# A change to a kernel

A Trainium2 kernel in Tile for eight cores. Each change is traced through the code before it is run; then its result is given, and at the end why.

## The inputs

From the reference program:

~~~python
kernel_name = 'mk_seq_preln_d1_jaxref_r8_f2b9a6'
_drawn_inputs = setup_float32
def setup_float32(seed: int=0):
    np.random.seed(seed)
    _w = jnp.asarray
    def _L0_attn_setup():
        import jax, jax.numpy as jnp
        import numpy as np
        D_MODEL = 256
        N_HEADS = 16
        N_KV = 4
        GROUP = N_HEADS // N_KV
        D_K = D_MODEL // N_HEADS
        D_V = D_MODEL // N_KV
        THETA = 10000.0
        Q_DIM = N_HEADS * D_K
        K_DIM = N_KV * D_K
        V_DIM = N_KV * D_V
        def _apply_rope(t, sin, cos):
            half = t.shape[-1] // 2
            x1, x2 = (t[..., :half], t[..., half:])
            rot = jnp.concatenate([-x2, x1], axis=-1)
            return t * cos + rot * sin
        key = jax.random.key(0)
        k1, k2, k3 = jax.random.split(key, 3)
        x = jax.random.normal(k1, (2, 256, D_MODEL), dtype=jnp.float32)
        W_attn = jax.random.normal(k2, (D_MODEL, Q_DIM + K_DIM + V_DIM), dtype=jnp.float32) * 0.02
        W_out = jax.random.normal(k3, (N_HEADS * D_V, D_MODEL), dtype=jnp.float32) * 0.02
        b_out = jnp.zeros((D_MODEL,), dtype=jnp.float32)
        return {'x': x, 'W_attn': W_attn, 'W_out': W_out, 'b_out': b_out}
    _L0_attn_in = _L0_attn_setup()
    def _L0_ffn_setup():
        import jax, jax.numpy as jnp
        import numpy as np
        EPS = 1e-08
        def _quantize(w):
            gamma = jnp.mean(jnp.abs(w))
            return jnp.clip(jnp.round(w / (gamma + EPS)), -1.0, 1.0)
        def _bitlinear(x, w):
            return jnp.matmul(x, _quantize(w).T)
        key = jax.random.key(0)
        k1, k2, k3, k4 = jax.random.split(key, 4)
        d, h = (256, 704)
        x = jax.random.normal(k1, (4, 256, d), dtype=jnp.float32)
        w1 = jax.random.normal(k2, (h, d), dtype=jnp.float32)
        w2 = jax.random.normal(k3, (h, d), dtype=jnp.float32)
        w3 = jax.random.normal(k4, (d, h), dtype=jnp.float32)
        return {'x': x, 'w1': w1, 'w2': w2, 'w3': w3}
    _L0_ffn_in = _L0_ffn_setup()
    _d = {'L0_attn_x': _L0_attn_in['x'], 'L0_attn_W_attn': _L0_attn_in['W_attn'], 'L0_attn_W_out': _L0_attn_in['W_out'], 'L0_attn_b_out': _L0_attn_in['b_out'], 'L0_ffn_w1': _L0_ffn_in['w1'], 'L0_ffn_w2': _L0_ffn_in['w2'], 'L0_ffn_w3': _L0_ffn_in['w3']}
    _x0 = _d['L0_attn_x']
    _d['L0_attn_x'] = jax.random.normal(jax.random.fold_in(jax.random.key(0), 1), (1, 2048, 256), dtype=_x0.dtype)
    del _x0
    return _d
def setup_float32(seed=0):
    import zlib
    import numpy as np
    out = dict(_drawn_inputs(seed))
    spreads = {'L0_attn_b_out': (0.0, 0.304)}
    factors = {'L0_attn_W_attn': 6.77, 'L0_attn_W_out': 7.555}
    for name, (base, spread) in spreads.items():
        noise = np.random.default_rng([zlib.crc32(name.encode()), seed]).standard_normal(out[name].shape)
        drawn = base * np.exp(spread * noise) if base else spread * noise
        out[name] = jnp.asarray(drawn.astype(out[name].dtype))
    for name, factor in factors.items():
        out[name] = (out[name] * factor).astype(out[name].dtype)
    return out
def setup_inputs():
    return {k: jnp.asarray(v).astype(jnp.bfloat16) for k, v in setup_float32(0).items()}
~~~

## The kernel

This version passes the check below. Lines that stand in the diff are not repeated here, as marked.

~~~python
# ... lines 1 to 3 stand in the diff
F32 = mybir.dt.float32
BF16 = mybir.dt.bfloat16
F16 = mybir.dt.float16
ALU = mybir.AluOpType
ACTF = mybir.ActivationFunctionType
ENG = mybir.EngineType
D = 256
NH = 16
NG = 4
L = 2048
HID = 704
# ... lines 15 to 21 stand in the diff
        "L0_ffn_w1": (CORES, None),
        "L0_ffn_w2": (CORES, None),
        "L0_ffn_w3": (CORES, None),
    }
def _rope_table():
    inv = 1.0 / 10000.0 ** (np.arange(0, 16, 2, dtype=np.float32) / np.float32(16))
    fr = np.arange(L, dtype=np.float32)[:, None] * inv[None, :].astype(np.float32)
    s, c = np.sin(fr), np.cos(fr)
    return np.concatenate([c, c, -s, s], axis=1).astype(np.float32)
def _ap(view, offset, dims):
    return bass.AP(view.tensor, view.offset + offset, [list(view.ap[0])] + [list(d) for d in dims])
def kernel(tc, ins, outs):
    nc = tc.nc
    out = outs[0]
    x_d = ins["L0_attn_x"][0]
# ... lines 37 to 60 stand in the diff
        w2s = cp.tile([88, D], BF16, name="w2s")
        w3s = cp.tile([32, HID], BF16, name="w3s")
        xb = cp.tile([128, 2, D], F32, name="xb")
        nhalf = cp.tile([128, 1], F32, name="nhalf")
        onesf = cp.tile([128, 128], F32, name="onesf")
        send = [cp.tile([128, 384], BF16, name=f"send{t}") for t in range(2)]
# ... lines 67 to 119 stand in the diff
                rs = wk.tile([128, 1], F32, name="rs")
                nc.vector.bn_stats(out=st[:], in_=src)
                nc.vector.bn_aggr(out=mv[:], in_=st[:])
# ... lines 123 to 150 stand in the diff
                    nc.tensor.matmul(pqq, xT[:, k], wq, start=k == 0, stop=False, skip_group_check=True)
                    nc.tensor.matmul(
                        pq[:, 256:320], xT[:, k], wa[:, k, 256:320], start=False, stop=k == 1, skip_group_check=True
# ... lines 154 to 195 stand in the diff
            def compact():
                for i in range(1, 8):
                    for t in range(2):
                        src = recv[t][:, bass.ds(slots[i], 1)].rearrange("p r f -> p (r f)")
                        nc.vector.tensor_copy(out=kc[t][:, i], in_=src[:, 0:128].bitcast(F16))
# ... lines 201 to 212 stand in the diff
                        o = n * 176 + k * 88
                        nc.tensor.transpose(p[:, o : o + 88], w[:, k * 128 : (k + 1) * 128], ident[0:88, 0:88])
                for b in range(HB):
                    m = min(128, HID - b * 128)
                    o = 352 + b * 32
                    nc.tensor.transpose(p[0:m, o : o + 32], w3s[:, b * 128 : b * 128 + m], ident[0:32, 0:32])
                nc.vector.tensor_copy(out=wsend[:, 0:512], in_=p[:, 0:512])
                nc.vector.tensor_copy(out=wsend[0:64, 512:544], in_=p[0:64, 512:544])
                bcast(wrecv, wsend, 2)
            def weights_quant():
                tot = wk.tile([128, 3], F32, name="tot")
                nc.vector.tensor_reduce(
                    out=tot[:],
                    in_=wrecv[:, :, 544:550].bitcast(F32).rearrange("p r c -> p c r"),
# ... lines 227 to 234 stand in the diff
                nc.vector.tensor_scalar(out=th[:], in0=pg[:, 0:3], scalar1=0.5 * inv, scalar2=0.5e-8, op0=ALU.mult, op1=ALU.add)
                nc.vector.tensor_scalar(out=nth[:], in0=th[:], scalar1=-1.0, scalar2=None, op0=ALU.mult)
                def quant(dst, src, n):
                    shape = [128] + list(src.shape[1:])
                    neg = wk.tile([128, 8, 88], BF16, name="neg")
                    sz = int(np.prod(shape[1:]))
                    nv = neg[:].rearrange("p a b -> p (a b)")[:, 0:sz].rearrange("p (a b) -> p a b", b=shape[2])
                    nc.vector.tensor_scalar(out=nv, in0=src, scalar1=nth[:, n : n + 1], scalar2=None, op0=ALU.is_lt)
                    nc.vector.scalar_tensor_tensor(
                        out=dst, in0=src, scalar=th[:, n : n + 1], in1=nv, op0=ALU.is_gt, op1=ALU.subtract
                    )
                for n, dst in enumerate((w1q, w2q)):
# ... lines 247 to 336 stand in the diff
                for k in range(2):
                    nc.tensor.transpose(py[:, k], yn[:, k * 128 : (k + 1) * 128], identh[:])
# ... lines 339 to 359 stand in the diff
                        nc.scalar.activation(out=th[0:m, lo:hi], in_=pf[0:m, lo:hi], func=ACTF.Tanh, scale=0.5)
                        nc.vector.scalar_tensor_tensor(
                            out=hid[0:m, 2 * pr + lo : 2 * pr + hi],
                            in0=th[0:m, lo:hi],
                            scalar=1.0,
                            in1=pf[0:m, 2 + lo : 2 + hi],
                            op0=ALU.add,
# ... lines 367 to 424 stand in the diff
~~~

## The check

Each version is built for the chip and then run in the instruction-level simulator with its race detector on. The run must end, and the outputs must be finite and agree with the reference within bounds. A version can fail by a data race, a semaphore race, a deadlock, NaN or inf, wrong values, a read of memory that it has not written, or a refusal by the build. The simulator fills memory that was never written with NaN and refuses most reads of bytes that still belong to an earlier tile. Tile gives a tile its slot at its first write; tiles of one tag take their slots in the order in which the code first writes them, while other ready work may be reordered; a deadlock over slots is found when the kernel is built.

## Change 1, to the kernel above

~~~diff
--- before.py
+++ after.py
@@ -1,3 +1,4 @@
+from collections import deque
 import numpy as np
 import concourse.bass as bass
 from concourse import mybir
@@ -15,7 +16,6 @@
 NCORE = 8
 CORES = ("core_a", "core_b", "hbm")
 HB = 6
-BANKS = ((0, 6), (6, 12), (12, 16))
 def input_shard_spec():
     return {
         "L0_attn_x": (None, CORES, None),
@@ -37,24 +37,23 @@
     wa_d, wo_d, bo_d = ins["L0_attn_W_attn"], ins["L0_attn_W_out"], ins["L0_attn_b_out"]
     w1_d, w2_d, w3_d = ins["L0_ffn_w1"], ins["L0_ffn_w2"], ins["L0_ffn_w3"]
     rope_d = nc.inline_tensor(_rope_table(), name="rope_tab")
-    id_d = nc.inline_tensor(np.eye(128, dtype=np.float32), name="ident_tab")
+    id_d = nc.inline_tensor(np.eye(128, dtype=np.float16), name="ident_tab")
     pid_s = nc.sync.partition_id()
     pid_v = nc.vector.partition_id()
     slots = [None] + [nc.vector.snap((pid_v + i) % 8) for i in range(1, 8)]
     with (
         tc.sbuf_pool(name="const", bufs=1) as cp,
-        tc.sbuf_pool(name="pt", bufs=5) as ptp,
+        tc.sbuf_pool(name="pt", bufs=4) as ptp,
         tc.sbuf_pool(name="wk", bufs=2) as wk,
         tc.psum_pool(name="psS", bufs=2) as psS,
         tc.psum_pool(name="psA", bufs=1) as psA,
     ):
-        x_sb = cp.tile([128, 2, D], BF16, name="x_sb")
+        x_sb = [cp.tile([128, D], BF16, name=f"x_sb{t}") for t in range(2)]
         wa = cp.tile([128, 2, 576], BF16, name="wa")
         rope = cp.tile([128, 2, 32], F32, name="rope")
         ident = cp.tile([128, 128], BF16, name="ident")
         identh = cp.tile([128, 128], F16, name="identh")
         zero = cp.tile([128, 512], BF16, name="zero")
-        identf = cp.tile([128, 128], F32, name="identf")
         wo = cp.tile([128, 8, D], BF16, name="wo")
         bo = cp.tile([128, D], BF16, name="bo")
         w1s = cp.tile([88, D], BF16, name="w1s")
@@ -67,53 +66,56 @@
         recv = [cp.tile([128, 8, 384], BF16, name=f"recv{t}") for t in range(2)]
         kc = [cp.tile([128, 8, 128], F16, name=f"kc{t}") for t in range(2)]
         vc = [cp.tile([128, 8, 4, 65], BF16, name=f"vc{t}") for t in range(2)]
-        qz = [cp.tile([128, 4, 512], F16, name=f"qz{t}") for t in range(2)]
+        qz = [[cp.tile([128, 512], F16, name=f"qz{t}{g}") for g in range(4)] for t in range(2)]
+        own_p = {}
         wsend = cp.tile([128, 552], BF16, name="wsend")
         wrecv = cp.tile([128, 8, 552], BF16, name="wrecv")
         w1q = cp.tile([128, 2, HID], BF16, name="w1q")
         w2q = cp.tile([128, 2, HID], BF16, name="w2q")
         w3q = cp.tile([128, HB, D], BF16, name="w3q")
+        cT = [cp.tile([128, 8, 128], BF16, name=f"cT{t}") for t in range(2)]
         res = [cp.tile([128, D], BF16, name=f"res{t}") for t in range(2)]
         resr = [cp.tile([128, 8, D], BF16, name=f"resr{t}") for t in range(2)]
-        nc.sync.dma_start(out=x_sb[:], in_=x_d.rearrange("(t p) d -> p t d", p=128))
+        nc.sync.dma_start(out=x_sb[0][:], in_=x_d[0:128, :])
         nc.scalar.dma_start(out=wa[:], in_=wa_d[:, :].rearrange("(k p) n -> p k n", p=128))
-        nc.sync.dma_start(out=identf[:], in_=id_d[:, :])
+        nc.sync.dma_start(out=x_sb[1][:], in_=x_d[128:256, :])
+        nc.scalar.dma_start(out=identh[:], in_=id_d[:, :])
         nc.sync.dma_start(
             out=rope[:],
             in_=rope_d[:, :].rearrange("(r t p) c -> p r t c", p=128, t=2)[:, bass.ds(pid_s, 1)].rearrange("p r t c -> p (r t) c"),
         )
-        nc.scalar.dma_start(out=w1s[:], in_=w1_d[:, :])
+        nc.sync.dma_start(out=w1s[:], in_=w1_d[:, :])
         nc.sync.dma_start(out=w2s[:], in_=w2_d[:, :])
         nc.sync.dma_start(out=w3s[:], in_=w3_d[:, :])
         nc.sync.dma_start(out=bo[:], in_=bo_d[:].unsqueeze(0).to_broadcast([128, D]))
         nc.sync.dma_start(out=wo[:], in_=wo_d[:, :].rearrange("(b p) n -> p b n", p=128))
         rot = [[cp.tile([128, 640], F16, name=f"rot{t}{n}") for n in range(2)] for t in range(2)]
-        for t in range(2):
-            for n in range(2):
-                nc.gpsimd.memset(rot[t][n][:], 0.0)
-        nc.vector.memset(zero[:], 0.0)
-        for t in range(2):
-            nc.gpsimd.memset(qz[t][:].bitcast(F32), 0.0)
-        nc.vector.memset(nhalf[:], -0.5)
-        nc.vector.memset(onesf[:], 1.0)
-        nc.scalar.activation(out=wk.tile([128, 1], F32, name="warm")[:], in_=nhalf[:], func=ACTF.Exp)
-        for t in range(2):
-            nc.vector.memset(vc[t][:, :, :, 64:65], 1.0)
-        nc.vector.memset(wsend[:], 0.0)
-        nc.vector.tensor_copy(out=identh[:], in_=identf[:])
-        nc.vector.tensor_copy(out=ident[:], in_=identf[:])
+        for n in range(2):
+            nc.gpsimd.memset(rot[0][n][:].bitcast(F32), 0.0)
+        for g in range(4):
+            nc.gpsimd.memset(qz[0][g][:].bitcast(F32), 0.0)
         cc_ctx = tc.collective(
             replica_groups=[list(range(8))],
             shared_outs=[recv[0][:], recv[1][:], wrecv[:], resr[0][:], resr[1][:]],
             sems=5,
         )
-        with cc_ctx as cc, tc.manual_schedule(engines={ENG.PE, ENG.Activation}):
+        with cc_ctx as cc, tc.manual_schedule(engines={ENG.PE, ENG.Activation, ENG.DVE}):
+            nc.vector.memset(zero[:], 0.0)
+            nc.vector.memset(nhalf[:], -0.5)
+            nc.scalar.activation(out=wk.tile([128, 1], F32, name="warm")[:], in_=nhalf[:], func=ACTF.Exp)
+            nc.vector.memset(onesf[:], 1.0)
+            for t in range(2):
+                nc.vector.memset(vc[t][:, :, :, 64:65], 1.0)
             def bcast(dst, src, k):
                 inc = cc.remote_dma_broadcast_einops(
                     dst[:].bitcast(mybir.dt.uint16), src[:].bitcast(mybir.dt.uint16), remote_sem=cc.sems[k], repeat="R p f -> S p R f"
                 )
                 cc.wait_inc(cc.sems[k], inc, acquire=[dst[:]])
-            def layernorm_stats(src, nm):
+            def warm_pe(n):
+                w = psS.tile([128, 2, 512], F32, name="S")
+                for _ in range(n):
+                    nc.tensor.matmul(w[:, 0], zero[:, 0:128], zero[:], start=True, stop=True, skip_group_check=True)
+            def layernorm_stats(src):
                 st = wk.tile([128, 6], F32, name="st")
                 mv = wk.tile([128, 2], F32, name="mv")
                 ve = wk.tile([128, 1], F32, name="ve")
@@ -123,28 +125,23 @@
                 nc.vector.tensor_scalar(out=ve[:], in0=mv[:, 1:2], scalar1=1e-5, scalar2=None, op0=ALU.add)
                 nc.gpsimd.tensor_tensor(out=rs[:], in0=ve[:], in1=nhalf[:], op=ALU.pow)
                 return mv, rs
-            ln = []
-            xcs = []
-            for t in range(2):
-                mv, rs = layernorm_stats(x_sb[:, t], f"ln{t}")
+            rs_x = {}
+            def front_ln(t):
+                mv, rs_x[t] = layernorm_stats(x_sb[t][:])
                 xc = wk.tile([128, D], F16, name="xc")
-                nc.vector.tensor_scalar(out=xc[:], in0=x_sb[:, t], scalar1=mv[:, 0:1], scalar2=None, op0=ALU.subtract)
-                ln.append(rs)
-                xcs.append(xc)
-            def front_T(t):
-                p = psA.tile([128, 2, 128], F16, name="xT", tag="acc2" if t == 0 else "m")
+                nc.vector.tensor_scalar(out=xc[:], in0=x_sb[t][:], scalar1=mv[:, 0:1], scalar2=None, op0=ALU.subtract)
+                p = psA.tile([128, 2, 128], F16, name="xT", tag=("m", "po")[t])
                 for k in range(2):
-                    nc.tensor.transpose(p[:, k], xcs[t][:, k * 128 : (k + 1) * 128], identh[:])
+                    nc.tensor.transpose(p[:, k], xc[:, k * 128 : (k + 1) * 128], identh[:])
                 xT = wk.tile([128, 2, 128], F16, name="xTs")
-                nc.vector.tensor_copy(out=xT[:], in_=p[:])
-                return xT
+                return p, xT
             def front_qkv(t, xT):
                 if t == 0:
                     big = psS.tile([128, 2, 512], F32, name="S")
                     pq, pv = big[:, 0], big[:, 1]
                 else:
-                    pq = psA.tile([128, 512], F32, name="acc0")[:]
-                    pv = psA.tile([128, 512], F32, name="acc1")[:]
+                    pq = psA.tile([128, 512], F32, name="pq", tag="acc0")[:]
+                    pv = psA.tile([128, 512], F32, name="pv", tag="acc1")[:]
                 for k in range(2):
                     wq = wa[:, k, 0:256].rearrange("p (g j d) -> p j g d", g=4, j=4)
                     pqq = pq[:, 0:256].rearrange("p (j g d) -> p j g d", g=4, j=4)
@@ -154,42 +151,46 @@
                     )
                 for k in range(2):
                     nc.tensor.matmul(pv[:, 0:256], xT[:, k], wa[:, k, 320:576], start=k == 0, stop=k == 1)
-                rs = ln[t]
-                t1, t2 = rot[t]
-                qv = pq[:, 0:320].rearrange("p (h c) -> p h c", c=16)
-                t1v = t1[:].rearrange("p (h c) -> p h c", c=32)[:, :, 0:16]
-                t2v = t2[:].rearrange("p (h c) -> p h c", c=32)[:, :, 0:16]
-                cosb = rope[:, t, 0:16].unsqueeze(1).to_broadcast([128, 20, 16])
-                s0 = rope[:, t, 16:24].unsqueeze(1).to_broadcast([128, 20, 8])
-                s1 = rope[:, t, 24:32].unsqueeze(1).to_broadcast([128, 20, 8])
-                nc.vector.scalar_tensor_tensor(out=t1v, in0=qv, scalar=rs[:], in1=cosb, op0=ALU.mult, op1=ALU.mult)
-                nc.vector.scalar_tensor_tensor(out=t2v[:, :, 0:8], in0=qv[:, :, 8:16], scalar=rs[:], in1=s0, op0=ALU.mult, op1=ALU.mult)
-                nc.vector.scalar_tensor_tensor(out=t2v[:, :, 8:16], in0=qv[:, :, 0:8], scalar=rs[:], in1=s1, op0=ALU.mult, op1=ALU.mult)
-                if t == 0:
-                    nc.scalar.activation(out=send[t][:, 128:384], in_=pv[:, 0:256], func=ACTF.Copy, scale=rs[:])
-                else:
-                    nc.vector.tensor_scalar(out=send[t][:, 128:384], in0=pv[:, 0:256], scalar1=rs[:], scalar2=None, op0=ALU.mult)
-                return t1, t2
-            def front_rot(t, t1, t2):
-                if t == 0:
-                    big = psS.tile([128, 2, 512], F32, name="S")
-                    pq, pk = big[:, 0], big[:, 1, 0:128]
-                else:
-                    pq = psA.tile([128, 512], F32, name="acc2")[:]
-                    pk = psA.tile([128, 512], F32, name="m")[:, 0:128]
-                for n, tt in enumerate((t1, t2)):
-                    lk = tt[:, 512:640]
-                    nc.tensor.matmul(pk, lk, identh[:], start=n == 0, stop=n == 1)
-                nc.vector.tensor_copy(out=send[t][:, 0:128].bitcast(F16), in_=pk)
-                bcast(recv[t], send[t], t)
+                return pq, pv
+            def rope_part(t, pq, lo, hi):
+                n = hi - lo
+                rs = rs_x[t]
+                qv = pq[:, 16 * lo : 16 * hi].rearrange("p (h c) -> p h c", c=16)
+                t1v = rot[t][0][:, 32 * lo : 32 * hi].rearrange("p (h c) -> p h c", c=32)
+                t2v = rot[t][1][:, 32 * lo : 32 * hi].rearrange("p (h c) -> p h c", c=32)
+                cosb = rope[:, t, 0:16].unsqueeze(1).to_broadcast([128, n, 16])
+                s0 = rope[:, t, 16:24].unsqueeze(1).to_broadcast([128, n, 8])
+                s1 = rope[:, t, 24:32].unsqueeze(1).to_broadcast([128, n, 8])
+                nc.vector.scalar_tensor_tensor(
+                    out=t1v[:, :, 0:16], in0=qv, scalar=rs[:], in1=cosb, op0=ALU.mult, op1=ALU.mult
+                )
+                nc.vector.scalar_tensor_tensor(
+                    out=t2v[:, :, 0:8], in0=qv[:, :, 8:16], scalar=rs[:], in1=s0, op0=ALU.mult, op1=ALU.mult
+                )
+                nc.vector.scalar_tensor_tensor(
+                    out=t2v[:, :, 8:16], in0=qv[:, :, 0:8], scalar=rs[:], in1=s1, op0=ALU.mult, op1=ALU.mult
+                )
+            def rot_k(t):
+                pk = psA.tile([128, 512], F32, name="pk", tag="po")[:, 0:128]
+                for n in range(2):
+                    nc.tensor.matmul(pk, rot[t][n][:, 512:640], identh[:], start=n == 0, stop=n == 1)
+                return pk
+            def rot_q(t):
+                pqt = psA.tile([128, 512], F32, name="pqt", tag="m")[:]
                 for j in range(4):
-                    for n, tt in enumerate((t1, t2)):
-                        lq = tt[:, 128 * j : 128 * j + 128]
-                        nc.tensor.matmul(pq[:, j * 128 : (j + 1) * 128], lq, identh[:], start=n == 0, stop=n == 1)
-                for g in range(4):
-                    pr = slice(32 * g, 32 * g + 32)
-                    eng = nc.scalar.copy if (t == 0 and g % 2 == 0) else nc.vector.tensor_copy
-                    eng(out=qz[t][pr, g], in_=pq[pr, :])
+                    for n in range(2):
+                        nc.tensor.matmul(
+                            pqt[:, j * 128 : (j + 1) * 128],
+                            rot[t][n][:, 128 * j : 128 * j + 128],
+                            identh[:],
+                            start=n == 0,
+                            stop=n == 1,
+                        )
+                return pqt
+            def put_q(t, g, pqt, eng):
+                pr = slice(32 * g, 32 * g + 32)
+                eng(out=qz[t][g][pr, :], in_=pqt[pr, :])
+            def own_v(t):
                 nc.vector.tensor_copy(
                     out=vc[t][:, 0, :, 0:64], in_=send[t][:, 128:384].rearrange("p (g e) -> p g e", e=64)
                 )
@@ -201,12 +202,14 @@
                         nc.vector.tensor_copy(
                             out=vc[t][:, i, :, 0:64], in_=src[:, 128:384].rearrange("p (g e) -> p g e", e=64)
                         )
-            def weights_send():
+            def weights_sums():
+                nc.gpsimd.memset(wsend[:].bitcast(F32), 0.0)
                 sums = wsend[:, 544:550].bitcast(F32)
                 for n, (w, np_) in enumerate(((w1s, 88), (w2s, 88), (w3s, 32))):
                     nc.vector.tensor_reduce(
                         out=sums[0:np_, n : n + 1], in_=w[:], axis=mybir.AxisListType.X, op=ALU.add, apply_absolute_value=True
                     )
+            def weights_send():
                 p = psA.tile([128, 544], BF16, name="wT", tag="m")
                 for n, w in enumerate((w1s, w2s)):
                     for k in range(2):
@@ -227,8 +230,10 @@
                     axis=mybir.AxisListType.X,
                     op=ALU.add,
                 )
-                pg = psA.tile([128, 512], F32, name="m")
+                yield
+                pg = psA.tile([128, 512], F32, name="pg", tag="m")
                 nc.tensor.matmul(pg[:, 0:3], onesf[:], tot[:], start=True, stop=True)
+                yield True
                 th = wk.tile([128, 3], F32, name="th")
                 nth = wk.tile([128, 3], F32, name="nth")
                 inv = 1.0 / float(HID * D)
@@ -247,90 +252,111 @@
                     for k in range(2):
                         o = n * 176 + k * 88
                         quant(dst[:, k].rearrange("p (r i) -> p r i", i=88), wrecv[:, :, o : o + 88], n)
+                        yield
                 for b in range(HB):
                     o = 352 + b * 32
                     quant(w3q[:, b].rearrange("p (r i) -> p r i", i=32), wrecv[:, :, o : o + 32], 2)
+                    if b % 2:
+                        yield
                 for t in range(2):
-                    nc.gpsimd.tensor_tensor(out=xb[:, t], in0=x_sb[:, t], in1=bo[:], op=ALU.add)
+                    nc.gpsimd.tensor_tensor(out=xb[:, t], in0=x_sb[t][:], in1=bo[:], op=ALU.add)
             def emit_S(item):
-                ph, t, i, half = item
                 s = psS.tile([128, 2, 512], F32, name="S")
-                for gg in range(2):
-                    g = 2 * half + gg
-                    k = send[t][:, 0:128].bitcast(F16) if i == 0 else kc[t][:, i]
-                    nc.tensor.matmul(s[:, gg], k, qz[ph][:, g], start=True, stop=True)
+                if item[0] == "own":
+                    _, ph, t, half = item
+                    for gg in range(2):
+                        nc.tensor.matmul(
+                            s[:, gg], send[t][:, 0:128].bitcast(F16), qz[ph][2 * half + gg][:], start=True, stop=True
+                        )
+                else:
+                    _, ph, g, i = item
+                    for t in range(2):
+                        nc.tensor.matmul(s[:, t], kc[t][:, i], qz[ph][g][:], start=True, stop=True)
                 return s
             def emit_exp(item, s):
-                ph, t, i, half = item
-                if ph == 1 and i == 0:
-                    p = cp.tile([128, 1024], BF16, name=f"pB{t}{half}")
+                if item[0] == "own":
+                    p = cp.tile([128, 1024], BF16, name="own_p%d%d%d" % item[1:])
+                    own_p[item[1:]] = p
                 else:
                     p = ptp.tile([128, 1024], BF16, name="P")
                 nc.scalar.activation(out=p[:], in_=s[:].rearrange("p a b -> p (a b)"), func=ACTF.Exp, scale=0.25)
                 return p
             accs = {}
-            def get_acc(ph):
-                if ph not in accs:
-                    accs[ph] = [psA.tile([128, 512], F32, name=f"acc{b}") for b in range(3)]
-                return accs[ph]
-            def emit_PV(item, p):
-                ph, t, i, half = item
-                acc = get_acc(ph)
-                for hh in range(8):
-                    h = 8 * half + hh
-                    b = next(n for n, (lo, hi) in enumerate(BANKS) if lo <= h < hi)
-                    o = (h - BANKS[b][0]) * 65
-                    first = t == 0 and i == 0
-                    last = t == 1 and i == 7
+            def pv4(ph, g, p, off, t, i, last=False):
+                first = (ph, g) not in accs
+                if first:
+                    accs[ph, g] = psA.tile([128, 512], F32, name="acc", tag=f"acc{g % 2}")
+                for j in range(4):
                     nc.tensor.matmul(
-                        acc[b][:, o : o + 65],
-                        p[:, hh * 128 : (hh + 1) * 128],
-                        vc[t][:, i, h // 4, :],
-                        start=first and h == BANKS[b][0],
+                        accs[ph, g][:, j * 65 : j * 65 + 65],
+                        p[:, off + j * 128 : off + (j + 1) * 128],
+                        vc[t][:, i, g, :],
+                        start=first and j == 0,
                         stop=last,
                         skip_group_check=True,
                     )
-            def epilogue(ph):
-                tail = ph == 1
-                acc = get_acc(ph)
-                ctx = wk.tile([128, NH, 64], BF16, name="ctx")
-                rl = wk.tile([128, NH], F32, name="rl")
-                for b, (lo, hi) in enumerate(BANKS):
-                    n = hi - lo
-                    av = acc[b][:, 0 : n * 65].rearrange("p (h e) -> p h e", e=65)
-                    nc.vector.reciprocal(out=rl[:, lo:hi].unsqueeze(2), in_=av[:, :, 64:65])
-                    nc.vector.tensor_tensor(
-                        out=ctx[:, lo:hi],
-                        in0=av[:, :, 0:64],
-                        in1=rl[:, lo:hi].unsqueeze(2).to_broadcast([128, n, 64]),
-                        op=ALU.mult,
+            def pv_own(ph, g):
+                for t in range(2):
+                    pv4(ph, g, own_p[ph, t, g // 2], (g % 2) * 512, t, 0)
+            def pv_item(item, p):
+                _, ph, g, i = item
+                for t in range(2):
+                    pv4(ph, g, p, t * 512, t, i, last=i == 7)
+            po_t = {}
+            def group_ep(ph, g, tail=False):
+                av = accs[ph, g][:, 0:260].rearrange("p (h e) -> p h e", e=65)
+                rl = wk.tile([128, 4], F32, name="rl")
+                nc.vector.reciprocal(out=rl[:].unsqueeze(2), in_=av[:, :, 64:65])
+                ctx = [wk.tile([128, 2, 64], BF16, name=f"ctx{u}") for u in range(2)]
+                for u in range(2):
+                    if tail and u:
+                        for h in range(2):
+                            nc.scalar.activation(
+                                out=ctx[1][:, h], in_=av[:, 2 + h, 0:64], func=ACTF.Copy, scale=rl[:, 2 + h : 3 + h]
+                            )
+                    else:
+                        nc.vector.tensor_tensor(
+                            out=ctx[u][:],
+                            in0=av[:, 2 * u : 2 * u + 2, 0:64],
+                            in1=rl[:, 2 * u : 2 * u + 2].unsqueeze(2).to_broadcast([128, 2, 64]),
+                            op=ALU.mult,
+                        )
+                yield
+                yield
+                if tail:
+                    pTs = [psA.tile([128, 128], BF16, name="ctxT", tag="m"), psA.tile([128, 128], BF16, name="ctxT", tag="acc0")]
+                else:
+                    pT = psA.tile([128, 2, 128], BF16, name="ctxT", tag="m")
+                    pTs = [pT[:, 0], pT[:, 1]]
+                for u in range(2):
+                    nc.tensor.transpose(pTs[u][:], ctx[u][:].rearrange("p h e -> p (h e)"), ident[:]) if tail else nc.tensor.transpose(
+                        pTs[u], ctx[u][:].rearrange("p h e -> p (h e)"), ident[:]
                     )
-                yield
-                pT = psA.tile([128, 8, 128], BF16, name="ctxT", tag="m")
-                cT = wk.tile([128, 8, 128], BF16, name="ctxTs")
-                for c in range(4):
-                    for u in range(2):
-                        blk = 2 * c + u
-                        nc.tensor.transpose(
-                            pT[:, blk], ctx[:, 2 * blk : 2 * blk + 2].rearrange("p h e -> p (h e)"), ident[:]
-                        )
-                    yield
-                for c in range(2):
-                    eng = nc.scalar.copy if (tail and c == 1) else nc.vector.tensor_copy
-                    eng(out=cT[:, 4 * c : 4 * c + 4], in_=pT[:, 4 * c : 4 * c + 4])
-                yield
-                po = psA.tile([128, 512], F32, name="m")
-                for blk in range(8):
-                    nc.tensor.matmul(po[:, 0:256], cT[:, blk], wo[:, blk], start=blk == 0, stop=blk == 7)
-                    if blk % 2:
-                        yield
+                if tail:
+                    nc.vector.tensor_copy(out=cT[ph][:, 2 * g], in_=pTs[0][:])
+                    nc.scalar.copy(out=cT[ph][:, 2 * g + 1], in_=pTs[1][:])
+                else:
+                    nc.vector.tensor_copy(out=cT[ph][:, 2 * g : 2 * g + 2], in_=pT[:])
+                yield
+                yield
+                if g == 0:
+                    po_t[ph] = psA.tile([128, 512], F32, name="po")
+                for u in range(2):
+                    blk = 2 * g + u
+                    nc.tensor.matmul(po_t[ph][:, 0:256], cT[ph][:, blk], wo[:, blk], start=blk == 0, stop=blk == 7)
+                yield
+            def ffn(ph, tail=False):
+                po = po_t[ph]
                 y = wk.tile([128, D], F32, name="y")
                 nc.vector.tensor_tensor(out=y[:], in0=po[:, 0:256], in1=xb[:, ph], op=ALU.add)
-                mv, rs = layernorm_stats(y[:], f"l2{ph}")
+                mv, rs = layernorm_stats(y[:])
                 yn = wk.tile([128, D], F16, name="yn")
                 nc.vector.tensor_scalar(
                     out=yn[:], in0=y[:], scalar1=mv[:, 0:1], scalar2=rs[:], op0=ALU.subtract, op1=ALU.mult
                 )
+                if tail:
+                    warm_pe(8)
+                yield
                 yield
                 yield
                 py = psA.tile([128, 2, 128], F16, name="yT", tag="m")
@@ -339,21 +365,25 @@
                 yT = wk.tile([128, 2, 128], F16, name="yTs")
                 nc.vector.tensor_copy(out=yT[:], in_=py[:])
                 yield
+                yield
                 hid = wk.tile([128, HB, 128], F16, name="hid")
+                if tail:
+                    sA = psS.tile([128, 2, 512], F32, name="S")
+                    sB = psS.tile([128, 2, 512], F32, name="S")
                 for pr in range(3):
-                    if tail and pr:
-                        pf = psA.tile([128, 4, 128], F32, name="pf", tag=f"acc{pr}")
+                    if tail:
+                        pf = (sA[:, 0], sA[:, 1], sB[:, 0])[pr].rearrange("p (a b) -> p a b", b=128)
                     else:
-                        pf = psA.tile([128, 4, 128], F32, name="pf", tag="m")
-                    for n, wq in enumerate((w1q, w2q)):
-                        for u in range(2):
-                            b = 2 * pr + u
-                            m = min(128, HID - b * 128)
+                        pf = psA.tile([128, 4, 128], F32, name="pf", tag="m")[:]
+                    for u in range(2):
+                        b = 2 * pr + u
+                        m = min(128, HID - b * 128)
+                        for n, wq in enumerate((w1q, w2q)):
                             for k in range(2):
                                 nc.tensor.matmul(
                                     pf[0:m, 2 * n + u], wq[:, k, b * 128 : b * 128 + m], yT[:, k], start=k == 0, stop=k == 1
                                 )
-                        yield
+                            yield True
                     th = wk.tile([128, 2, 128], BF16, name="tanh")
                     parts = ((0, 2, 128),) if pr < 2 else ((0, 1, 128), (1, 2, 64))
                     for lo, hi, m in parts:
@@ -367,58 +397,104 @@
                             op1=ALU.mult,
                         )
                     yield
-                p3 = psA.tile([128, 512], F32, name="m")
+                p3 = sB[:, 1] if tail else psA.tile([128, 512], F32, name="p3", tag="m")[:]
                 for b in range(HB):
                     m = min(128, HID - b * 128)
                     nc.tensor.matmul(p3[:, 0:256], hid[0:m, b], w3q[0:m, b], start=b == 0, stop=b == HB - 1)
                     if b % 2:
-                        yield
+                        yield b < HB - 1
                 nc.vector.scalar_tensor_tensor(
                     out=res[ph][:], in0=p3[:, 0:256], scalar=0.5, in1=y[:], op0=ALU.mult, op1=ALU.add
                 )
                 bcast(resr[ph], res[ph], 3 + ph)
-                nc.sync.dma_start(
-                    out=out[0].rearrange("(r t p) d -> p t r d", t=2, p=128)[:, ph], in_=resr[ph][:]
-                )
-                yield
-            own = lambda ph: [(ph, t, 0, h) for t in range(2) for h in range(2)]
-            rem = lambda ph: [(ph, t, i, h) for i in range(1, 8) for t in range(2) for h in range(2)]
-            items = own(0) + own(1) + rem(0) + rem(1)
+                nc.sync.dma_start(out=out[0].rearrange("(r t p) d -> p t r d", t=2, p=128)[:, ph], in_=resr[ph][:])
+                yield
+            items = [("own", ph, t, h) for ph in range(2) for t in range(2) for h in range(2)]
+            items += [("rem", ph, g, i) for ph in range(2) for g in range(4) for i in range(1, 8)]
             ss, ps = {}, {}
-            warm = psS.tile([128, 2, 512], F32, name="S")
-            for _ in range(9):
-                nc.tensor.matmul(warm[:, 0], zero[:, 0:128], zero[:], start=True, stop=True, skip_group_check=True)
-            xT0 = front_T(0)
-            tt0 = front_qkv(0, xT0)
-            xT1 = front_T(1)
-            front_rot(0, *tt0)
+            warm_pe(7)
+            p0, xT0 = front_ln(0)
+            nc.vector.tensor_copy(out=xT0[:], in_=p0[:])
+            pq0, pv0 = front_qkv(0, xT0)
+            p1, xT1 = front_ln(1)
+            nc.vector.tensor_copy(out=xT1[:], in_=p1[:])
+            rope_part(0, pq0, 0, 20)
+            nc.scalar.activation(out=send[0][:, 128:384], in_=pv0[:, 0:256], func=ACTF.Copy, scale=rs_x[0][:])
+            pq1, pv1 = front_qkv(1, xT1)
+            pk0 = rot_k(0)
+            pqt0 = rot_q(0)
+            nc.vector.tensor_copy(out=send[0][:, 0:128].bitcast(F16), in_=pk0)
+            bcast(recv[0], send[0], 0)
+            put_q(0, 0, pqt0, nc.scalar.copy)
+            put_q(0, 1, pqt0, nc.vector.tensor_copy)
             ss[0] = emit_S(items[0])
+            for n in range(2):
+                nc.gpsimd.memset(rot[1][n][:].bitcast(F32), 0.0)
+            rope_part(1, pq1, 16, 20)
+            put_q(0, 2, pqt0, nc.scalar.copy)
+            put_q(0, 3, pqt0, nc.vector.tensor_copy)
             ss[1] = emit_S(items[1])
-            tt1 = front_qkv(1, xT1)
-            front_rot(1, *tt1)
-            compact()
-            weights_send()
-            delayed = []
-            ep = None
+            pk1 = rot_k(1)
+            nc.vector.tensor_copy(out=send[1][:, 0:128].bitcast(F16), in_=pk1)
+            for g in range(4):
+                nc.gpsimd.memset(qz[1][g][:].bitcast(F32), 0.0)
+            nc.vector.tensor_scalar(
+                out=send[1][:, 128:384], in0=pv1[:, 0:256], scalar1=rs_x[1][:], scalar2=None, op0=ALU.mult
+            )
+            bcast(recv[1], send[1], 1)
+            rope_part(1, pq1, 0, 16)
+            state = {}
+            def after_q1():
+                pqt1 = rot_q(1)
+                for g in range(4):
+                    put_q(1, g, pqt1, nc.vector.tensor_copy)
+                own_v(0)
+                own_v(1)
+                nc.vector.tensor_copy(out=ident[:], in_=identh[:])
+                weights_sums()
+            work, urgent = deque(), deque()
+            held = [None]
+            def step():
+                if held[0] is not None:
+                    queue = held[0]
+                elif urgent:
+                    queue = urgent
+                elif work:
+                    queue = work
+                else:
+                    return
+                try:
+                    held[0] = queue if next(queue[0]) else None
+                except StopIteration:
+                    held[0] = None
+                    queue.popleft()
+                    step()
             for n, it in enumerate(items):
-                if n == 24:
-                    weights_quant()
                 ps[n] = emit_exp(it, ss.pop(n))
                 if n + 2 < len(items):
                     ss[n + 2] = emit_S(items[n + 2])
-                if it[0] == 1 and it[2] == 0:
-                    delayed.append((it, ps.pop(n)))
-                else:
-                    if it[0] == 1 and delayed:
-                        ep = epilogue(0)
-                        next(ep)
-                        for d in delayed:
-                            emit_PV(*d)
-                        delayed = []
-                    emit_PV(it, ps.pop(n))
-                    if ep is not None:
-                        next(ep, None)
-            for _ in ep:
+                if n == 0:
+                    after_q1()
+                if n == 4:
+                    weights_send()
+                    compact()
+                    pv_own(0, 0)
+                if n == 6:
+                    pv_own(0, 1)
+                    work.append(weights_quant())
+                if it[0] == "rem":
+                    _, ph, g, i = it
+                    if (ph, g) not in accs:
+                        pv_own(ph, g)
+                    pv_item(it, ps.pop(n))
+                    if i == 7 and (ph, g) != (1, 3):
+                        urgent.append(group_ep(ph, g))
+                        if (ph, g) == (0, 3):
+                            work.append(ffn(0))
+                    step()
+            while work or urgent:
+                step()
+            for _ in group_ep(1, 3, tail=True):
                 pass
-            for _ in epilogue(1):
+            for _ in ffn(1, tail=True):
                 pass
~~~

### Trace

1. The diff in order, without judgement.
- Imports `deque`; drops `BANKS`. The identity table becomes float16 and is loaded straight into `identh`; `identf` goes. `pt` has 4 buffers instead of 5. `x_sb` becomes two tiles, loaded by two DMAs.
- `qz` becomes eight tiles; `own_p` (eight 2 KiB tiles) and `cT` (two 2 KiB tiles) are new.
- Memsets move; some go to GpSimd through a float32 view. DVE joins the manual schedule.
- The front is split into `front_ln`, `front_qkv`, `rope_part`, `rot_k`, `rot_q`, `put_q`, `own_v`.
- PSUM tags become `m`, `po`, `acc0`, `acc1`, plus two-bank `S` twice.
- Attention runs per group; `group_ep`, `ffn` and `weights_quant` are generators driven by `step()`.

2. PSUM space. `psS` holds two tiles of [128, 2, 512] float32, 4 KiB each, so four banks. `psA` has one bank for each of `m`, `po`, `acc0`, `acc1`. That is eight, which is what each partition has. No remaining `psA` tile names `acc2`.

3. SBUF growth. `own_p` adds 16 KiB and replaces 8 KiB of `pB`; `cT` adds 4 KiB where the double-buffered `ctx` and `ctxTs` of 2 KiB per buffer are gone; `pt` loses 2 KiB. Growth is small, so no total is formed.

4. Operands. `identh` is float16 and its table is `np.eye(128, dtype=np.float16)`, so the scalar-queue DMA does not cast. `rot[1][n][:].bitcast(F32)` has 320 words, `qz` 256, `wsend` 276. No GpSimd instruction touches PSUM: `pow` reads `ve` and `nhalf`, `xb` reads SBUF. The tail's `scale=rl[:, 2 + h : 3 + h]` is a [128, 1] float32 scalar.

5. Front, in queue order. PE: seven warm matmuls, transposes 0, qkv 0, transposes 1, qkv 1, `rot_k(0)`, `rot_q(0)`, S0, S1, `rot_k(1)`. Do slots close on a later instruction? `p1` holds `po` until the `xT1` copy, which DVE issues before `rope_part(0, ...)`; `pk0` takes `po` afterwards. `pqt0` takes `m` after the `xT0` copy. S0 takes the warm slot, S1 the slot of `big`, whose readers `rope_part(0)` and the `send[0]` activation come earlier. `pk1` waits on the `pk0` copy, also earlier. No wait points forwards.

6. Are `rot[1]` and `qz[1]` zeroed before partial writes? Both memsets are traced before `rope_part(1, pq1, 16, 20)` and `put_q(1, ...)`. `rot_k(1)` reads columns 512:640, which heads 16 to 20 write; `rot_q(1)` in `after_q1` reads 0:512, written by `rope_part(1, pq1, 0, 16)`. `ident` is copied in `after_q1`, before its first use in `weights_send` at n=4.

7. First trips. At n=0, `emit_S(items[2])` is ("own", 0, 1, 0) and reads `send[1]`, already written. At n=2, items[4] reads `qz[1][0]` and `qz[1][1]`, written by n=0. At n=4, `pv_own(0, 0)` reads `own_p[0,0,0]` and `own_p[0,1,0]`, made at n=0 and 2. At n=6, `pv_own(0, 1)` reads the other halves of these tiles; items[8] reads `kc`, filled by `compact()` at n=4. `accs[0,0]` needs `acc0` back from `pq1`, last read by `rope_part(1, pq1, 0, 16)`, earlier.

8. Accumulation flags. In `pv4` only j=0 of a group's first call has `start`. The Trainium skill's PSUM page says this clears the written bits of the whole bank on the quadrants; columns 65 to 259 then overwrite on first touch and add later. Nothing else writes that bank until `group_ep` reads it. `po` starts only at blk 0 and keeps its own bank across yields. In `pf`, each (u, n) pair ends before the next starts.

9. Indexing. Remainder items put t=0 and t=1 in columns 0:512 and 512:1024, and `pv_item` reads `t * 512`. Own items put two groups there; `pv_own` reads `(g % 2) * 512` of half `g // 2`. Head 4g+j sits at 65j, `ctx[u]` holds heads 4g+2u and the next, and blk = 2g+u selects the matching rows of `wo`.

10. Can generators collide on `m`? The dangerous line is `yield b < HB - 1`: at b=5 it gives False, so `held` is released while `p3` still awaits its read. Were an urgent `group_ep` then to reach its transpose and copy, that DVE copy would stand ahead of the `p3` read and the two would wait on each other. The steps must be counted.

11. `weights_quant` starts at n=8; its `yield True` at n=9 holds the queue until `pg` is read at n=10. Yields 3 to 6 fall at n=10 to 13. `group_ep(0,0)` runs n=14 to 18 and ends at 19, giving yield 7; yield 8 is n=20. `group_ep(0,1)` runs 21 to 25, yield 9 is n=26, and `xb` is traced at n=27. `group_ep(0,2)` takes 28 to 32, `group_ep(0,3)` 35 to 39.

12. `ffn(0)` reaches its first yield at n=40, reading `po` and `xb`, and its second at 41. `group_ep(1,0)` takes 42 to 46; its new `po` at 46 follows that read. `ffn` yields 3 and 4 are n=47 and 48. `group_ep(1,1)` takes 49 to 53; yield 5 is 54. Yields 6 to 9 are True at 55 to 58, so `group_ep(1,2)`, queued at 56, waits; yield 10 at 59 lets go, after `pf` was read. It runs from 60 to 63, its last yield falling in the drain loop. Yields 11 to 24 of `ffn(0)` then run with `urgent` empty, so the b=5 release meets no rival. The suspicion ends in `while work or urgent:`.

13. Accumulator reuse: (0,2) starts at n=22 after the read at 14; (0,3) at 29 after 21; (1,0) at 36 after 28; (1,1) at 43 after 35; (1,2) at 50 after 42; (1,3) at 57 after 49. All point backwards.

14. Tail. `group_ep(1,3)` uses `m`, and `acc0`, whose last reader (1,2) ran at n=60. `warm_pe(8)`, `sA` and `sB` rotate through `S` after the last exp. `pf` uses three separate banks of them, and `p3` the fourth. `hid` at b=5 is written and read on 64 partitions.

15. Exchange. In data, each core's sends depend on nothing from a peer until `compact`, and `wsend` is broadcast in the trace before `compact` blocks DVE. `send[1]` is complete before its `bcast`. The five semaphores keep their roles: recv 0 and 1, weights 2, results 3 and 4. How the collective places its waits is not printed.

16. Weighing: no fault was found. The riskiest point is the shared `m` bank under the in-order DVE queue, closed by the step count and by `while work or urgent:`. What remains is unseen behaviour of the builder and the collective. The forecast is a pass.

Verdict before the run: it passes the check (chance of passing: 86 in 100).

### Result

The version passed the check.

## Why change 1 passed

A near version deadlocked:

~~~text
concourse.bass_interp.DeadlockException: Deadlock detected!
Tile ctxT_1267 (needed by I-1268, InstMatmult from kernel.py::332) is waiting for a slot of tag 'm' of pool 'psA' (bufs=1); all of that tag's slots are held by pf_1210.
If the tiles on a line above must be live at the same time, raise bufs= for their tag or give some of them another tag.
Core 0, ins I-1269, InstMatmult from kernel.py::332 deadlocked waiting for instruction I-1268, InstMatmult from kernel.py::332 to start in instruction I-1269
Core 0, ins I-1270, InstTensorCopy from kernel.py::339 deadlocked waiting for instruction I-1269, InstMatmult from kernel.py::332 to complete in instruction I-1270
[cut]
~~~

From that version to this one (the hunks that bear on the fault; 2 others are left out):

~~~diff
--- before.py
+++ after.py
@@ -384,5 +384,5 @@
                                     pf[0:m, 2 * n + u], wq[:, k, b * 128 : b * 128 + m], yT[:, k], start=k == 0, stop=k == 1
                                 )
-                            yield
+                            yield True
                     th = wk.tile([128, 2, 128], BF16, name="tanh")
                     parts = ((0, 2, 128),) if pr < 2 else ((0, 1, 128), (1, 2, 64))
@@ -452,12 +453,21 @@
                 nc.vector.tensor_copy(out=ident[:], in_=identh[:])
                 weights_sums()
-            work = deque()
+            work, urgent = deque(), deque()
+            held = [None]
             def step():
-                if work:
-                    try:
-                        next(work[0])
-                    except StopIteration:
-                        work.popleft()
-                        step()
+                if held[0] is not None:
+                    queue = held[0]
+                elif urgent:
+                    queue = urgent
+                elif work:
+                    queue = work
+                else:
+                    return
+                try:
+                    held[0] = queue if next(queue[0]) else None
+                except StopIteration:
+                    held[0] = None
+                    queue.popleft()
+                    step()
             for n, it in enumerate(items):
                 ps[n] = emit_exp(it, ss.pop(n))
@@ -479,12 +489,9 @@
                     pv_item(it, ps.pop(n))
                     if i == 7 and (ph, g) != (1, 3):
-                        cur = work.popleft() if work else None
-                        work.appendleft(group_ep(ph, g))
-                        if cur is not None:
-                            work.appendleft(cur) if False else work.insert(1, cur)
+                        urgent.append(group_ep(ph, g))
                         if (ph, g) == (0, 3):
                             work.append(ffn(0))
                     step()
-            while work:
+            while work or urgent:
                 step()
             for _ in group_ep(1, 3, tail=True):
~~~

The weakest place is the single bank of tag `m`, shared by `group_ep` and `ffn` through `step()`, on PE, Activation and DVE queues kept in traced order.

By the yield counts, `ffn(0)` writes the first piece of its first `pf` at n=55. At n=56 `group_ep(1, 2)` is queued, with three of four `pf` pieces and the tanh still untraced. `yield True` after each piece sets `held[0]`, so `step()` ignores `urgent` until the plain `yield` at n=59, by which time the readers of `pf` are traced. `group_ep(1, 2)` begins at n=60, and its transposes come at n=62.

The near version had a bare `yield` there, and `work.appendleft(group_ep(ph, g))` put the group first. By the same count its transposes would come at n=58, ahead of the other `pf` matmuls on PE. The message shows this: `ctxT_1267` waits for tag `m`, held by `pf_1210`, and I-1269 waits behind I-1268. That the pair is `group_ep(1, 2)` and the first `pf` is likely; the message does not name them.

The deciding rule, from code and message: with `bufs=1`, a tile's remaining accesses must not be queued behind the next first write of its tag. The near version gave no program.

On a chip. No chip run of this version is shown, and a pass in the simulator leaves that open.

The trace in hindsight. The forecast was right. Step 12 decided it: the True yields at n=55 to 58 make `group_ep(1,2)` wait from 56 to 60, which is where the near version broke. Step 10 feared the release before the `p3` read; the count in step 12 answers it, since `urgent` is empty once `group_ep(1,2)` ends in the drain loop, and the pass agrees. The recount gives 9 yields in `weights_quant`, 5 in `group_ep` and 24 in `ffn(0)`, as the trace has them. Step 15 left the placing of the collective's waits open; `cc.wait_inc` by default holds no engine and delays later accesses to the acquired buffers, and the run passed.

To carry over. When generators that share a one-buffer PSUM tag are interleaved on manually ordered engines, count yields to each point where another generator may cut in, and check that no tile of that tag still has untraced accesses there if the other generator first writes a new tile of that tag.
